# A change to a kernel

A Trainium2 kernel in raw Bass. Each change is traced through the code before it is run; then its result is given, and at the end why.

## The inputs

From the reference program:

~~~python
kernel_name = 'mk_flamingo_gated_d4_seqx_r8_5169d8'
~~~

The reference program's inputs, by name, type and shape:

~~~text
x: float32 [8, 128, 128]
ctx_1024: float32 [8, 128, 128]
g_xattn: float32 [4]
g_ffn: float32 [4]
L0_xattn_Wi_w: float32 [8, 384]
L0_xattn_Wi_b: float32 [8]
L0_xattn_Wf_w: float32 [8, 384]
L0_xattn_Wf_b: float32 [8]
L0_xattn_gn_w: float32 [128]
L0_xattn_gn_b: float32 [128]
L0_ffn_Wg: float32 [128, 8]
L0_ffn_W_in: float32 [8, 128, 512]
L0_ffn_W_out: float32 [8, 256, 128]
L1_xattn_W: float32 [128, 256]
L1_xattn_b: float32 [128]
L1_ffn_w_gate: float32 [384, 128]
L1_ffn_w_up: float32 [384, 128]
L1_ffn_w_down: float32 [128, 384]
L2_xattn_Wk1: float32 [16, 128, 8]
L2_xattn_Wv1: float32 [16, 128, 8]
L2_xattn_Wq1: float32 [16, 128, 8]
L2_xattn_Wo1: float32 [128, 128]
L2_xattn_bo1: float32 [128]
L2_xattn_Wk2: float32 [16, 128, 8]
L2_xattn_Wv2: float32 [16, 128, 8]
L2_xattn_Wq2: float32 [16, 128, 8]
L2_xattn_Wo2: float32 [128, 128]
L2_xattn_bo2: float32 [128]
L2_xattn_Wf: float32 [128, 128]
L2_xattn_bf: float32 [128]
L2_xattn_g1: float32 [128]
L2_xattn_b1: float32 [128]
L2_xattn_g2: float32 [128]
L2_xattn_b2: float32 [128]
L2_xattn_g3: float32 [128]
L2_xattn_b3: float32 [128]
L2_ffn_router_w: float32 [8, 128]
L2_ffn_w13: float32 [8, 128, 512]
L2_ffn_w2: float32 [8, 256, 128]
L3_xattn_Wq: float32 [128, 128]
L3_xattn_bq: float32 [128]
L3_xattn_Wk: float32 [128, 128]
L3_xattn_bk: float32 [128]
L3_xattn_Wv: float32 [128, 128]
L3_xattn_bv: float32 [128]
L3_xattn_Wo: float32 [128, 128]
L3_xattn_bo: float32 [128]
L3_ffn_gate_W: float32 [128, 8]
L3_ffn_W1: float32 [8, 128, 64]
L3_ffn_b1: float32 [8, 64]
L3_ffn_W2: float32 [8, 64, 128]
L3_ffn_b2: float32 [8, 128]
L3_ffn_Ws1: float32 [128, 64]
L3_ffn_bs1: float32 [64]
L3_ffn_Ws2: float32 [64, 128]
L3_ffn_bs2: float32 [128]
L3_ffn_route_scale: float32 []
~~~

## The kernel

This version passes the check below. Parts that the changes do not touch are left out, as marked.

~~~python
from contextlib import ExitStack
import concourse.bass as bass
from concourse import mybir
F32 = mybir.dt.float32
F16 = mybir.dt.float16
BF16 = mybir.dt.bfloat16
I16 = mybir.dt.int16
I32 = mybir.dt.int32
ALU = mybir.AluOpType
ACT = mybir.ActivationFunctionType
AX = mybir.AxisListType
NB = 8
P = 128
D = 128
NE = 8
F = 256
CAP = 320
I1 = 384
H0, D0 = 8, 16
HA, DA = 16, 8
SLOT0, SLOTA = 64, 32
PSUM_BANKS, BANK = 8, 512
MASKED = -1.0e30
MAGIC = 12582912.0
QMAX = 32767.0
QMAX4 = 7.0
FPS = 2
HALF = 4
CUTS = [(0, 512), (512, 1536), (1536, 2560), (2560, 3072)]
NORMS = {"x0_norm": 1e-5, "x0_group": 1e-5, "x1_norm": 1e-5, "x1_out": 1e-5, "f1_down": 1e-5, "a_wo": 1e-6,
         "b_wo": 0.25e-6, "b_f": 1e-6, "b_last": 1e-5, "x3_norm": 1e-5, "c_wo": 1e-5}
EPS = sorted(set(NORMS.values()))
NORM_OF = {"x0_z": "x0_norm", "f0_z": "x0_group", "x1_z": "x1_norm", "f1_z": "x1_out", "x2_z": "f1_down",
           "a_norm": "a_wo", "b_norm": "b_wo", "b_last": "b_f", "f2_z": "b_last", "x3_z": "x3_norm", "f3_z": "c_wo"}
Z_STAGES = ("x0_z", "f0_z", "x1_z", "f1_z", "x2_z", "f2_z", "x3_z", "f3_z")
T_STAGES = tuple(s[:2] + "_t" for s in Z_STAGES)
ATT = ["stack", "max", "again", "exp", "av", "back", "wt"]
CHAINS = {
    "n0": ["x0_norm", "x0_z", "x0_t", "x0_gate"],
    "fg": ["x0_forget"],
    "s0": ["split0"],
    "w1": ["w1"],
    "w8": ["w8_scale", "w8_units", "w8_whole", "w8_back", "w8"],
    "x0": ["x0_split", "x0_stack", "x0_score", "x0_value", "x0_back", "x0_group", "f0_z", "f0_t"],
    "r0": ["f0_route", "f0_count"],
    "rt": ["router", "scale_rows"],
# ... lines 47 to 59 left out
    "r3": ["f3_route", "f3_up", "f3_gt", "f3_gate", "f3_down", "f3_back"],
}
BATCHES = [(b, b, b // HALF) for b in range(NB)]
EXPERTS = [((e, g), e, g) for g in range(FPS) for e in range(NE)]
HALVES = [(g, 0, g) for g in range(FPS)]
ITEMS = {
    "n0": BATCHES, "x0": BATCHES, "x1": BATCHES, "x2": BATCHES, "x3": BATCHES, "ck": BATCHES, "f0": EXPERTS, "f2": EXPERTS,
    "r2": HALVES, "r3": HALVES,
    "s0": [(e, e, 0) for e in range(NE)], "so": [(e, e, 0) for e in range(NE)], "s2": [(e, e, 0) for e in range(NE)],
    "w8": [(i, i, 0) for i in range(3)], "u1": [((c, g), FPS * c + g, 0) for c in range(3) for g in range(FPS)],
}
PLACE = {
    "x0_norm": [1, 2, 3, 5, 7, 9, 11, 13], "x0_z": [4, 6, 8, 10, 12, 19, 24, 25],
    "x0_t": [14, 15, 20, 21, 26, 28, 29, 32], "x0_gate": [16, 17, 22, 23, 27, 31, 33, 34],
    "x0_split": [18, 30, 38, 45, 47, 53, 59, 66], "x0_forget": [35], "split0": [41, 72, 81, 94, 95, 103, 105, 107],
    "x0_stack": [36, 37, 42, 50, 55, 61, 67, 76], "x0_score": [39, 40, 48, 54, 60, 65, 74, 82],
    "x0_value": [43, 44, 51, 57, 63, 70, 78, 85], "x0_back": [46, 52, 58, 64, 71, 79, 83, 86],
    "x0_group": [49, 56, 62, 69, 77, 84, 90, 92], "f0_z": [68, 73, 75, 80, 88, 96, 97, 98],
    "f0_t": [87, 89, 91, 93, 99, 101, 104, 106], "w1": [100],
    "f0_up": [102, 110, 115, 118, 120, 123, 127, 131, 135, 139, 144, 149, 152, 156, 165, 172], "f0_route": [108],
    "f0_cut": [109, 113, 117, 119, 122, 126, 130, 133, 137, 140, 145, 150, 154, 163, 169, 175], "f0_count": [111],
    "router": [112], "f0_down": [114, 116, 121, 124, 125, 129, 134, 138, 143, 146, 153, 161, 162, 168, 174, 181],
    "w8_scale": [128, 136, 148], "w8_units": [132, 151, 167], "w8_whole": [141, 170, 184],
    "x1_norm": [142, 155, 158, 160, 183, 185, 187, 189], "x1_z": [147, 159, 166, 171, 186, 191, 193, 201],
    "x1_t": [157, 176, 182, 197, 202, 203, 205, 210], "w8_back": [164, 173, 226],
    "x1_out": [177, 178, 188, 199, 204, 206, 214, 215], "split2": [179, 212, 218, 221, 233, 235, 243, 251],
    "f1_z": [180, 192, 208, 209, 211, 216, 219, 223], "split_out": [190, 195, 198, 220, 227, 236, 239, 265],
# ... lines 87 to 118 left out
def schedule():
    steps = []
    for phase, names in CHAINS.items():
        items = [item for item, _, _ in ITEMS.get(phase, [(0, 0, 0)])]
        for name in names:
            steps += [(place, name, item) for place, item in zip(PLACE[name], items)]
    return [("setup", 0)] + [(name, item) for _, name, item in sorted(steps, key=lambda step: step[0])]
UNITS = {
    "setup": ["ctx0", "ctx1", "gate_w"], "w1": ["u", "bq"], "w8": ["u"], "router": ["u"],
    "x0_forget": ["csum", "at", "m"], "x0_stack": ["qk", "am"], "x0_score": ["e0", "e1", "s0", "s1"],
    "x0_value": ["u"], "x0_back": ["u"], "f0_route": ["logit"], "f0_count": ["cum", "total"], "x1_out": ["u"], "f1_scale": ["b"],
    "f1_up": ["up", "gate"], "f1_gate": ["b"], "f1_prod": ["b"], "f1_out": ["b"], "f1_down": ["u"],
    "ctx_kv": ["u"], "b_qt": ["t"], "b_q": ["q"], "b_ft": ["t"], "b_f": ["f"], "f2_route": ["logit"],
# ... lines 132 to 134 left out
}
UNITS |= {t: ["u"] for t in T_STAGES}
UNITS |= {f + "_up": ["a0", "g0", "a1", "g1"] for f in ("f0", "f2")} | {f + "_down": ["u"] for f in ("f0", "f2")}
for _m in "abc":
    UNITS |= {_m + "_kv": [] if _m == "b" else ["qkv"], _m + "_stack": ["qk"], _m + "_max": [f"s{i}" for i in range(4)],
              _m + "_again": ["q"], _m + "_exp": [f"t{i}" for i in range(4)], _m + "_av": ["av"], _m + "_back": ["back"],
              _m + "_wt": ["t"], _m + "_wo": ["wo"]}
def psum_units(stage, item):
    if stage == "x0_gate":
        return ["gates"] if item == 0 else []
    return UNITS.get(stage, [])
WARM = {
    ("setup", 0): 9, ("x0_t", 0): 2, ("x0_t", 1): 2, ("x0_t", 2): 2, ("x0_t", 3): 2, ("x0_forget", 0): 8,
    ("x0_stack", 0): 3, ("x0_value", 0): 2, ("x0_back", 0): 1, ("x0_score", 2): 1, ("x0_back", 1): 1,
    ("x0_stack", 4): 2, ("x0_value", 3): 5, ("x0_score", 4): 2, ("x0_stack", 5): 2, ("x0_value", 4): 1,
    ("x0_value", 5): 1, ("x0_back", 4): 1, ("x0_score", 6): 2, ("x0_stack", 7): 2, ("x0_value", 6): 4,
    ("x0_score", 7): 2, ("x0_back", 6): 3, ("x0_value", 7): 3, ("x0_back", 7): 5, ("f0_t", 0): 2, ("f0_t", 2): 5,
    ("f0_t", 3): 3, ("f0_t", 5): 6, ("f0_up", (0, 0)): 1, ("f0_t", 6): 2, ("f0_t", 7): 1, ("f0_route", 0): 2,
    ("f0_up", (1, 0)): 3, ("f0_count", 0): 7, ("x1_out", 1): 2, ("f0_down", (7, 1)): 1, ("x1_t", 2): 2,
    ("x1_out", 2): 1, ("ctx_kv", 0): 2, ("w8", 0): 1, ("x1_t", 3): 1, ("x1_out", 3): 4, ("x1_t", 5): 3,
    ("x1_out", 5): 3, ("x1_t", 7): 1, ("f1_t", 2): 5, ("f1_t", 3): 1, ("f1_t", 4): 4, ("f1_t", 7): 3,
    ("f1_scale", 0): 1, ("f1_up", (0, 0)): 4, ("f1_gate", 0): 5, ("ctx_kv", 1): 6, ("ctx_kv", 4): 8,
    ("ctx_kv", 5): 5, ("ctx_kv", 6): 7, ("f1_prod", 0): 4, ("f1_out", 0): 8, ("ctx_kv", 7): 1, ("x2_t", 0): 1,
    ("a_back", 5): 2, ("a_av", 7): 1, ("b_stack", 3): 1, ("b_qt", 4): 1, ("b_q", 4): 1, ("a_wt", 7): 1,
    ("b_exp", 2): 1, ("b_max", 5): 1, ("b_ft", 0): 2, ("b_wt", 2): 2, ("b_stack", 7): 3, ("b_f", 1): 2,
    ("b_exp", 5): 2, ("b_again", 6): 1, ("b_again", 7): 1, ("b_wt", 4): 1, ("b_ft", 3): 4, ("b_wt", 5): 2,
# ... lines 161 to 165 left out
class Banks:
    def __init__(self, order, psum, full, free):
        self.psum, self.full, self.free = psum, full, free
        self.place = {}
        n = 0
        for stage, item in order:
            for name in psum_units(stage, item):
                self.place[stage, item, name] = (n % PSUM_BANKS, n // PSUM_BANKS)
                n += 1
    def tile(self, *key):
        k, _ = self.place[key]
        return self.psum[:, k * BANK:(k + 1) * BANK]
    def take(self, pe, *key):
        k, turn = self.place[key]
        if turn:
            pe.wait_ge(self.free[k], turn)
        return self.psum[:, k * BANK:(k + 1) * BANK]
    def freed(self, *key):
        k, turn = self.place[key]
        return self.free[k], turn + 1
    def filled_at(self, *key):
        k, turn = self.place[key]
        return self.full[k], turn + 1
    def fill(self, ins, *key):
        ins.then_inc(self.full[self.place[key][0]], 1)
    def filled(self, eng, *key):
        k, turn = self.place[key]
        eng.wait_ge(self.full[k], turn + 1)
    def emptied(self, eng, *key):
        k, turn = self.place[key]
        eng.wait_ge(self.free[k], turn + 1)
    def get(self, eng, *key):
        self.filled(eng, *key)
        return self.tile(*key)
class Chain:
    def __init__(self, eng, own):
        self.eng, self.own, self.count, self.last = eng, own, {}, None
    def do(self, ins, sem=None):
        sem = self.own if sem is None else sem
        if isinstance(sem, tuple):
            ins.then_inc(sem[0], 1)
            self.last = sem
            return
        ins.then_inc(sem, 1)
        n = self.count[sem.name] = self.count.get(sem.name, 0) + 1
        self.last = (sem, n)
    def sync(self):
        self.eng.wait_ge(*self.last)
def bc(ap, shape):
    return ap.to_broadcast(list(shape))
def gated_stack(nc, t):
    order = schedule()
    with ExitStack() as ctx:
        def sb(name, shape, dt=F32):
            return ctx.enter_context(nc.sbuf_tensor(name, shape, dt))
        sems = {}
        def sem(name):
            if name not in sems:
                sems[name] = ctx.enter_context(nc.semaphore(name))
            return sems[name]
# ... lines 226 to 233 left out
        ident16 = sb("ident16", [P, P], F16)
# ... lines 235 to 248 left out
        phase = sb("phase", [P, 8192])
        work = sb("work", [P, 4096])
        win = stage_f32[:, :].rearrange("p (e f) -> p e f", e=NE)
        winh = {k: t_[:, 0:NE * F].bitcast(F16).rearrange("p (e f) -> p e f", e=NE) for k, t_ in split.items()}
        winl = {k: t_[:, NE * F:2 * NE * F].bitcast(F16).rearrange("p (e f) -> p e f", e=NE) for k, t_ in split.items()}
        def carve(region, *tiles):
            at_, out = 0, []
            for shape, dt in tiles:
                n = 1
                for k in shape:
                    n *= k
                words = n if dt == F32 else n // 2
                v_ = region[:, at_:at_ + words]
                if dt != F32:
                    v_ = v_.bitcast(dt)
                names = " ".join("abcd"[:len(shape)])
                if len(shape) > 1:
                    v_ = v_.rearrange(f"p ({names}) -> p {names}", **{"abcd"[i]: shape[i] for i in range(1, len(shape))})
                out.append(v_)
                at_ += words
            assert at_ <= region.shape[1]
            return out
# ... lines 271 to 317 left out
        def vec(name):
            return rows[:, vecs.index(name), :]
# ... lines 320 to 352 left out
        q_scale = sb("q_scale", [P, len(q_cols)])
        q_unit = sb("q_unit", [P, len(q_cols)])
        q_step = sb("q_step", [P, len(q_cols)])
        q_inv = sb("q_inv", [P, len(q_cols)])
        q_last = sb("q_last", [P, 1])
        qs = sb("qs", [P, NB, HA, SLOTA], F16)
        ks = sb("ks", [P, NB, HA, SLOTA], F16)
        rden = sb("rden", [P, 2, HA])
        t2 = c
        hh = t1
        acc = at
        mst, am, q0, k0, qk0, avT0, sq = carve(
            phase, ((NB * H0, SLOT0), F16), ((2, 8, P), F16), ((2, H0, SLOT0), F16),
            ((2, H0, SLOT0), F16), ((2, 8, P), F16), ((2, 2, P), F32), ((2, D), F32))
        up, gt, uq_ = carve(phase, ((3, NB * P), F32), ((3, NB * P), F32), ((3 * NB * P,), F16))
        uq = uq_.bitcast(I16)
        xq = c[:, :, :].rearrange("p b d -> p (b d)")
        pT, qkT = carve(phase, ((2, 4, 4, P), F32), ((NB, 8, P), F16))
        act, hidh, hidl = carve(work, ((2, 2, BANK), F32), ((2, 2, BANK), F16), ((2, 2, BANK), F16))
        gq = work[:, 0:1536].bitcast(I16)
        pq = work[:, 1536:3072].bitcast(I16)
        n0 = D0 + 1
        v0, ast = carve(work, ((NB, H0 * n0 + SLOTA - n0), F32), ((NB * H0, SLOT0), F16))
        at_names = ("a_wt", "b_qt", "b_wt", "b_ft", "c_wt")
        sg, *at_tiles = carve(split["f0"], ((3, NB * P), F32), *[((P,), F32)] * len(at_names))
        sgf = sg[:, :, :].rearrange("p c q -> p (c q)")
        sig32 = sgf.bitcast(I32)
        gtf = gt[:, :, :].rearrange("p c q -> p (c q)")
        h3s = [carve(split[f], ((5, BANK), F32))[0] for f in ("f0", "f2")]
        atT = dict(zip(at_names, at_tiles))
        avT, q32 = carve(wout[:, :, :, :].rearrange("p e c d -> p (e c d)"), ((2, 4, P), F32), ((2, 3, D), F32))
        q2T = cmeanB[:, HALF:NB, :].rearrange("p b q -> p (b q)").bitcast(F16).rearrange("p (n j q) -> p n j q", n=2, j=4)
        (vAw,) = carve(late, ((NB, HA * (DA + 1) + SLOTA - DA - 1), F32))
        vA = vAw[:, :, 0:HA * (DA + 1)].rearrange("p b (h d) -> p b h d", h=HA)
        (dec,) = carve(split["f2"], ((4, 4, P), F32))
        dec = dec.rearrange("p (b j) h q -> p b j h q", b=2)
        gT = cmeanB[0:2 * NE, 0:HALF, :].rearrange("p b q -> p (b q)").bitcast(F16).rearrange("p (b q) -> p b q", b=NB)
        q_of = {n: i for i, n in enumerate(q_cols)}
        def col(tile, name, n=1):
            return tile[:, q_of[name]:q_of[name] + n]
        psum = ctx.enter_context(nc.psum_tensor("psum", [P, PSUM_BANKS * BANK], F32))
# ... lines 394 to 396 left out
        def turns(*stages):
            return {o: n for n, o in enumerate(o for o in order if o[0] in stages)}
# ... lines 399 to 409 left out
        def groups(tile, n):
            return tile.rearrange("p (i g) q -> p g i q", g=n)
        def as16(tile):
            return tile.bitcast(F16)
        done = sem("stored")
# ... lines 415 to 461 left out
        for g, _, _ in loads:
            n_loads[g] = n_loads.get(g, 0) + 16
        def loaded(eng, *groups):
            for g in groups:
                eng.wait_ge(sem("loaded_" + g), n_loads[g])
        @block.sync
        def _(sp):
            with nc.allow_non_contiguous_dma(reason="weights laid out once"):
                for g, dst, src in loads:
                    if g == "win2" and dst is win:
                        sp.wait_ge(sem("win_split"), NE)
                    if g == "win2" and dst is not win:
                        sp.wait_ge(sem("wout_split"), NE)
                    sp.dma_start(dst, src).then_inc(sem("loaded_" + g), 16)
            for b in range(NB):
                if b % HALF < 2:
                    sp.wait_ge(sem("x_final"), b // HALF + 1)
                else:
                    banks.emptied(sp, "f3_back", b // HALF, "back")
                sp.dma_start(t["out"][b], x[:, b, :]).then_inc(done, 16)
            sp.wait_ge(done, 16 * NB)
        @block.gpsimd
        def _(pool):
            ch = Chain(pool, sem("pool_step"))
            def rsqrt(col, ready):
                pool.wait_ge(*ready)
                ch.do(pool.tensor_tensor(rstd[:, col:col + 1], mv[:, col, 1:2], mhalf[:, 0:1], ALU.pow), sem("rstd_ready"))
            for stage, b in order:
# ... lines 490 to 518 left out
                elif stage == "x0_split":
# ... lines 520 to 530 left out
                    if b == 0:
# ... lines 532 to 535 left out
                        ch.sync()
                    pool.wait_ge(sem("x0_z"), b + 1)
                    ch.do(pool.tensor_tensor(x[:, b, :], x[:, b, :], vec("L0_xattn_gn_b"), ALU.add), sem("x_biased"))
                elif stage == "a_exp":
# ... lines 540 to 582 left out
                elif stage in ("x2_z", "x3_z"):
                    pool.wait_ge(sem(stage), b + 1)
                    ch.do(pool.tensor_tensor(x[:, b, :], x[:, b, :], rows_of({"x2_z": "L2_xattn_b3", "x3_z": "L3_xattn_bo"}[stage]), ALU.add),
                          sem(stage + "_plus"))
                elif stage == "f3_route" and b == 0:
                    loaded(pool, "l3")
                    pool.wait_ge(sem("tg_ready"), 1)
                    ch.do(pool.tensor_tensor(bs2g[:, :], bs2[:, :], tg[:, 7:8], ALU.mult), sem("bs2g_ready"))
                    pool.wait_ge(sem("b16_high"), 1)
                    ch.do(pool.tensor_tensor(b16[:, 1, :], b32[:, :], b16[:, 0, :], ALU.subtract), sem("b16_ready"))
                elif stage == "f1_scale":
                    banks.filled(pool, "w1", 0, "u")
                    pool.wait_ge(sem("xq_ready"), 2)
                    ch.do(pool.memset(vAw[:, :, :], 0.0))
                    ch.sync()
                    ch.do(pool.memset(vA[:, :, :, DA:DA + 1], 1.0), sem("vA_ones"))
                elif stage == "x0_back":
                    pool.wait_ge(sem("hv_ready"), b + 1)
                    ch.do(pool.tensor_tensor(hr[:, b, :], hv[:, b, :], mhalf[:, :], ALU.pow), sem("hr_ready"))
                if stage in NORMS:
                    rsqrt(b, (sem("stats_ready"), norm_turn[stage, b]))
                if stage == "x0_norm" and b == HALF:
                    banks.emptied(pool, "setup", 0, "gate_w")
                    ch.do(pool.tensor_tensor(wifT[:, 1, :], wifT[:, 1, :], wifT[:, 2, :], ALU.add), sem("w_kv_ready"))
        @block.tensor
        def _(pe):
            mm_ = nc.tensor.matmul
            tr = nc.tensor.transpose
            def one(out, a, b_):
                return mm_(out, a, b_, start=True, stop=True)
            def add_bias(out, first, n=1):
                return mm_(out, minus16[:, :], bias16[:, first:first + n, :].rearrange("p i d -> p (i d)"), start=True, stop=False)
            def plus(out, a, b_):
                return mm_(out, a, b_, start=False, stop=True)
            def to_T(key, b):
                pe.wait_ge(sem(key[:2] + "_z"), b + 1)
                u = banks.take(pe, key, b, "u")
                banks.fill(tr(u[:, 0:P], z[:, b, :], ident[:, :]), key, b, "u")
            for stage, b in order:
                if stage == "setup":
                    pe.wait_ge(sem("ident_ready"), 1)
                    pe.wait_ge(sem("ident16_ready"), 2)
                for _ in range(WARM.get((stage, b), 0)):
                    u = banks.take(pe, stage, b, psum_units(stage, b)[0])
                    one(u.rearrange("p (h q) -> p h q", h=4), identb[:, :], bc(identb[:, :].unsqueeze(1), [P, 4, P]))
                if stage == "setup":
                    loaded(pe, "c")
                    for i in range(2):
                        u = banks.take(pe, "setup", 0, f"ctx{i}")
                        for j in range(4):
                            last = tr(u[:, j * P:(j + 1) * P], c[:, 4 * i + j, :], ident[:, :])
                        banks.fill(last, "setup", 0, f"ctx{i}")
                    loaded(pe, "wif")
                    u = banks.take(pe, "setup", 0, "gate_w")
                    for j in range(3):
                        last = tr(u[:, j * 2 * H0:(j + 1) * 2 * H0], wif[:, j * D:(j + 1) * D], ident[0:2 * H0, 0:2 * H0])
                    banks.fill(last, "setup", 0, "gate_w")
                elif stage == "w1":
# ... lines 641 to 660 left out
                elif stage == "x0_gate":
# ... lines 662 to 666 left out
                    o = u0[:, b * 2 * H0:(b + 1) * 2 * H0]
                    mm_(o, cT[:, b, :], wifT[:, 1, :], start=True, stop=False)
                    banks.emptied(pe, "x0_t", b, "u")
                    last = mm_(o, zT[:, b, :], wifT[:, 0, :], start=False, stop=True)
                    if b == NB - 1:
                        banks.fill(last, "x0_gate", 0, "gates")
                elif stage == "x0_forget":
                    pe.wait_ge(sem("const_ready"), 1)
                    pe.wait_ge(sem("log_forget"), 1)
# ... lines 676 to 678 left out
                    u = banks.take(pe, stage, 0, "at")
                    banks.fill(tr(u[0:NB * H0, 0:P], ga[:, :, :].rearrange("p b h -> p (b h)"), ident[:, :]), stage, 0, "at")
                    pe.wait_ge(sem("mT_ready"), 1)
                    u = banks.take(pe, stage, 0, "m")
                    banks.fill(tr(u[:, 0:NB * H0], mT[:, :], ident[0:NB * H0, 0:NB * H0]), stage, 0, "m")
                elif stage == "x0_stack":
                    if b == 0:
                        pe.wait_ge(sem("ident16_ready"), 2)
                    pe.wait_ge(sem("q0_ready"), b + 1)
                    pe.wait_ge(sem("k0_ready"), b + 1)
                    u = as16(banks.take(pe, stage, b, "qk"))
                    for i, st in enumerate((q0, k0)):
                        for j in range(4):
                            o = (4 * i + j) * P
                            last = tr(u[:, o:o + P], st[:, b % 2, 2 * j:2 * j + 2, :].rearrange("p h s -> p (h s)"), ident16[:, :])
                    banks.fill(last, stage, b, "qk")
                    u = as16(banks.take(pe, stage, b, "am"))
                    pe.wait_ge(sem("am_ready"), 1)
                    for i, st in enumerate((ast, mst)):
                        for j in range(4):
                            h = b * H0 + 2 * j
                            o = (4 * i + j) * P
                            last = tr(u[:, o:o + P], st[:, h:h + 2, :].rearrange("p h s -> p (h s)"), ident16[:, :])
                    banks.fill(last, stage, b, "am")
                elif stage == "x0_score":
                    if b == 0:
                        pe.wait_ge(sem("ident16_ready"), 2)
                    banks.emptied(pe, "x0_stack", b, "am")
                    us = [banks.take(pe, stage, b, f"e{g}") for g in range(2)]
                    for g in range(2):
                        mm_(us[g], identb[:, :], maskT[:, :, :].rearrange("p h q -> p (h q)"), start=True, stop=False)
                    for j in range(4):
                        for g in range(2):
                            r = 64 * g
                            last = mm_(us[g][:, j * P:(j + 1) * P], am[r:r + 6, b % 2, j, :], am[r:r + 6, b % 2, 4 + j, :],
                                       start=False, stop=(j == 3))
                            if j == 3:
                                banks.fill(last, stage, b, f"e{g}")
                    banks.emptied(pe, "x0_stack", b, "qk")
                    us = [banks.take(pe, stage, b, f"s{g}") for g in range(2)]
                    for j in range(4):
                        for g in range(2):
                            r = 64 * g
                            last = one(us[g][:, j * P:(j + 1) * P], qk0[r:r + 48, b % 2, 4 + j, :], qk0[r:r + 48, b % 2, j, :])
                            if j == 3:
                                banks.fill(last, stage, b, f"s{g}")
                elif stage == "x0_value":
                    pe.wait_ge(sem("v0_ready"), b + 1)
                    u = banks.take(pe, stage, b, "u")
                    for g in range(2):
                        banks.emptied(pe, "x0_score", b, f"s{g}")
                        for j in range(4):
                            h = 2 * j + g
                            last = one(u[32 * j:32 * j + SLOTA, g * P:(g + 1) * P], v0[:, b, h * n0:h * n0 + SLOTA], dec[:, b % 2, g, j, :])
                    banks.fill(last, stage, b, "u")
                elif stage == "x0_back":
                    banks.emptied(pe, "x0_value", b, "u")
                    u = banks.take(pe, stage, b, "u")
                    for g in range(2):
                        last = tr(u[:, g * P:(g + 1) * P], avT0[:, b % 2, g, :], ident[:, :])
                    banks.fill(last, stage, b, "u")
                elif stage in ("f0_route", "f2_route", "f3_route"):
                    w = {"f0_route": wg0, "f2_route": routerT, "f3_route": wg3}[stage]
                    if stage == "f2_route" and b == 0:
                        banks.emptied(pe, "router", 0, "u")
                    if stage == "f3_route":
                        loaded(pe, "l3")
                    own = range(NB) if stage == "f0_route" else range(HALF * b, HALF * (b + 1))
                    u = banks.take(pe, stage, b, "logit")
# ... lines 748 to 980 left out
        def _(act_):
            ch = Chain(act_, sem("act_step"))
            A = nc.scalar.activation
            def heads(src):
                return src.rearrange("p (h d) -> p h d", h=HA)
            def twice(out, src, signal=None):
                ch.do(A(out, bc(src.unsqueeze(2), [P, HA, 2, DA]), ACT.Copy), signal)
            def copy_free(stage, b, name, out, view, room=None):
                u = banks.get(act_, stage, b, name)
                if room is not None:
                    act_.wait_ge(*room)
                ch.do(A(out, view(u), ACT.Copy), banks.freed(stage, b, name))
            for stage, b in order:
# ... lines 994 to 1027 left out
                elif stage in ("split0", "split2"):
                    f = "f0" if stage == "split0" else "f2"
                    if b == 0:
                        loaded(act_, *(("win", "wout") if f == "f0" else ("win2",)))
                        if f == "f2":
                            banks.filled(act_, "x0_value", NB - 1, "u")
                    if f == "f0":
                        ch.do(A(wout16[:, 0, b, :, :], wout[:, b, :, :], ACT.Copy))
                    ch.do(A(winh[f][:, b, :], win[:, b, :], ACT.Copy), sem("win_high"))
                elif stage == "split_out":
                    if b == 0:
                        loaded(act_, "win2")
                        banks.filled(act_, "f0_down", list(down_turn)[NE * FPS - 1][1], "u")
                    ch.do(A(wout16[:, 0, b, :, :], wout[:, b, :, :], ACT.Copy), sem("wout_high"))
                elif stage in ("f0_cut", "f2_cut"):
                    n = up_turn[stage[:2] + "_up", b]
                    for k in range(2):
                        banks.emptied(act_, stage[:2] + "_up", b, f"g{k}")
                        if n >= 2 and k == 0:
                            banks.filled(act_, *list(down_turn)[n - 2], "u")
                        ch.do(A(hidh[:, n % 2, k, :], act[:, n % 2, k, :], ACT.Copy), sem("hid_high"))
                elif stage == "x0_forget":
                    act_.wait_ge(sem("abs_f"), 1)
                    ch.do(A(ga[:, :, :], ga[:, :, :], ACT.Exp, scale=-1.0))
                    ch.sync()
                    ch.do(A(gb[:, :, :], ga[:, :, :], ACT.Ln, bias=1.0), sem("softplus"))
                    banks.emptied(act_, stage, 0, "m")
                    ch.do(A(floor[:, :, :], gb[:, :, :], ACT.Exp, scale=-1.0), sem("floor_ready"))
                elif stage == "x0_stack":
                    copy_free(stage, b, "qk", qk0[:, b % 2, :, :], lambda u: as16(u).rearrange("p (s q) -> p s q", s=8),
                              banks.filled_at("x0_score", b - 2, "s1") if b >= 2 else None)
                    copy_free(stage, b, "am", am[:, b % 2, :, :], lambda u: as16(u).rearrange("p (s q) -> p s q", s=8))
                elif stage == "x0_score":
                    for j in range(2):
                        u = banks.get(act_, stage, b, f"e{j}")
                        if b >= 2 and j == 0:
                            banks.filled(act_, "x0_value", b - 2, "u")
                        ch.do(A(dec[:, b % 2, j, :, :], u.rearrange("p (h q) -> p h q", h=4), ACT.Exp), banks.freed(stage, b, f"e{j}"))
                elif stage == "x0_value":
                    copy_free(stage, b, "u", avT0[:, b % 2, :, :], lambda u: u[:, 0:2 * P].rearrange("p (g q) -> p g q", g=2),
                              banks.filled_at("x0_back", b - 2, "u") if b >= 2 else None)
                elif stage == "x0_back":
                    u = banks.get(act_, stage, b, "u")[:, 0:2 * P].rearrange("p (g j r) -> p g j r", g=2, j=4)
                    if b >= 2:
                        act_.wait_ge(sem("hv_ready"), b - 1)
                    ch.do(A(sq[:, b % 2, :].rearrange("p (g j d) -> p g j d", g=2, j=4), u[:, :, :, 0:D0], ACT.Square), sem("sq_ready"))
                elif stage in ("f0_route", "f2_route", "f3_route"):
                    bs = slice(0, NB) if stage == "f0_route" else slice(HALF * b, HALF * (b + 1))
                    if stage == "f3_route":
                        u = banks.get(act_, stage, b, "logit")[:, 0:HALF * NE].rearrange("p (b e) -> p b e", b=HALF)
                        ch.do(A(pr[:, bs, :], u, ACT.Exp, scale=-1.0), banks.freed(stage, b, "logit"))
                    else:
                        banks.emptied(act_, stage, b, "logit")
                        ch.do(A(pr[:, bs, :], lg[:, bs, :], ACT.Exp), sem("route_exp"))
                    if stage == "f3_route" and b == 0:
                        loaded(act_, "l3")
                        ch.do(A(b16[:, 0, :], b32[:, :], ACT.Copy), sem("b16_high"))
                elif stage == "f3_gt":
                    copy_free(stage, b, "gt", gT[:, 4 * b:4 * b + 4, :], lambda u: as16(u)[0:2 * NE, 0:BANK].rearrange("p (b q) -> p b q", b=4))
                elif stage in ("f0_up", "f2_up"):
                    e, g = b
# ... lines 1089 to 1122 left out
                elif stage in ("a_kv", "b_kv", "c_kv"):
                    m = stage[0]
                    if m == "a" and b == 0:
                        act_.wait_ge(sem("stacks_filled"), 1)
                        act_.wait_ge(sem("vA_ones"), 1)
                    if m == "b":
# ... lines 1129 to 1179 left out
        def _(dve):
            ch = Chain(dve, sem("dve_step"))
            v = nc.vector
            tt, ts, stt = v.tensor_tensor, v.tensor_scalar, v.scalar_tensor_tensor
            def free_of(*key):
                return banks.freed(*key)
            def get(stage, b, name):
                return banks.get(dve, stage, b, name)
            def norm_stats(stage, src, b):
                st_ = stats[:, EPS.index(NORMS[stage]), norm_turn[stage, b] % 2, :]
                ch.do(v.bn_stats(st_[:, 0:6], src))
                ch.sync()
                ch.do(v.bn_aggr(mv[:, b, :], st_), sem("stats_ready"))
            def normalise(stage, out, src, b, signal):
                turn = norm_turn[NORM_OF[stage], b]
                dve.wait_ge(sem("rstd_ready"), turn)
                ch.do(ts(out, src, mv[:, b, 0:1], rstd[:, b:b + 1], ALU.subtract, ALU.mult), signal)
            def affine(stage, out, src, b, tmp, gain, plus, signal):
                dve.wait_ge(sem("rstd_ready"), norm_turn[NORM_OF[stage], b])
                ch.do(stt(tmp, src, mv[:, b, 0:1], gain, ALU.subtract, ALU.mult))
                ch.sync()
                ch.do(stt(out, tmp, rstd[:, b:b + 1], plus, ALU.mult, ALU.add), signal)
            def twice(out, src, n):
                ch.do(v.tensor_copy(out, bc(src.unsqueeze(2), [P, n, 2, src.shape[-1]])))
            def low(b, src, i, signal=None):
                st = (qs, ks)[i][:, b, :, :]
                lo = 2 if i == 0 else 1
                ch.do(tt(st[:, :, lo * DA:(lo + 1) * DA], src.rearrange("p (h d) -> p h d", h=HA), st[:, :, 0:DA], ALU.subtract), signal)
            def pick(i, bs, nb):
                ch.sync()
                ch.do(v.tensor_reduce(top[:, bs, 0], eq[:, bs, :], AX.X, ALU.max))
                ch.sync()
                ch.do(tt(oh[:, i, bs, :], eq[:, bs, :], bc(top[:, bs, :], [P, nb, NE]), ALU.is_equal),
                      sem("oh_ready") if i and nb == NB else None)
            def largest(values, bs, nb):
                ch.sync()
                ch.do(v.tensor_reduce(top[:, bs, 0], values, AX.X, ALU.max))
                ch.sync()
                ch.do(tt(eq[:, bs, :], values, bc(top[:, bs, :], [P, nb, NE]), ALU.is_equal))
                ch.sync()
                ch.do(tt(eq[:, bs, :], eq[:, bs, :], rank[:, bs, :], ALU.mult))
            def second(bs, nb):
                ch.sync()
                ch.do(stt(p2[:, bs, :], oh[:, 0, bs, :], -3.0e38, pr[:, bs, :], ALU.mult, ALU.add))
                largest(p2[:, bs, :], bs, nb)
                pick(1, bs, nb)
            def global_max(stage, n):
                u = get(stage, 0, "b")[:, 0:n * P].rearrange("p (c q) -> p c q", c=n)
                ch.do(v.tensor_reduce(gmax[:, 0:n], u, AX.X, ALU.max), free_of(stage, 0, "b"))
                dve.wait_ge(*free_of(stage, 0, "b"))
            def scale_of(name, n, signal):
                s_, un, st_, iv = (col(t_, name, n) for t_ in (q_scale, q_unit, q_step, q_inv))
                ch.do(ts(s_, gmax[:, 0:n], st_[:, 0:1], 1e-12, ALU.mult, ALU.max))
                ch.sync()
                ch.do(v.reciprocal(iv, s_))
                ch.sync()
                ch.do(tt(iv, iv, un, ALU.mult), signal)
                ch.sync()
            def unit_of(name, n):
                ch.do(ts(col(q_step, name, n), col(q_unit, name, n), 1.0 / QMAX, None, ALU.mult))
            for stage, b in order:
                if stage == "setup":
                    ch.do(v.memset(ast.rearrange("p h s -> p (h s)").bitcast(F32), 0.0))
                    ch.do(v.memset(magic[:, :], MAGIC))
                    ch.do(v.memset(unmagic[:, :], -MAGIC))
                    ch.do(v.memset(stats[:, :, :, 6:8], 0.0))
                    for i, eps in enumerate(EPS):
                        ch.do(v.memset(stats[:, i, :, 8:9], eps * D))
                    ch.do(v.memset(ones[:, :], 1.0), sem("ones_ready"))
                elif stage == "x0_split":
                    if b == 0:
                        ch.do(v.memset(mst.rearrange("p h s -> p (h s)").bitcast(F32), 0.0))
                        ch.do(v.memset(q0[:, :, :, 3 * D0:SLOT0], 0.0))
                        ch.do(v.memset(k0[:, :, :, 3 * D0:SLOT0], 0.0), sem("stack_zeros"))
                        ch.sync()
                        ch.do(v.memset(ast[:, :, 3:6], 1.0))
                        ch.do(v.memset(mst[:, :, 0:3], 1.0))
                        ch.do(v.memset(qs[:, :, :, 3 * DA:4 * DA], 0.0))
                        ch.do(v.memset(ks[:, :, :, 3 * DA + 1:4 * DA], 0.0))
                        ch.do(v.memset(ks[:, :, :, 3 * DA:3 * DA + 1], 1.0), sem("stacks_filled"))
                    qq = q0[:, b % 2, :, :]
                    zb = z[:, b, :].rearrange("p (h d) -> p h d", h=H0)
                    if b >= 2:
                        banks.filled(dve, "x0_stack", b - 2, "qk")
                    dve.wait_ge(sem("x0_z"), b + 1)
                    twice(qq[:, :, 0:2 * D0].rearrange("p h (s d) -> p h s d", d=D0), zb, H0)
                    ch.sync()
                    ch.do(tt(qq[:, :, 2 * D0:3 * D0], zb, qq[:, :, 0:D0], ALU.subtract), sem("q0_ready"))
                elif stage == "w1":
                    ch.do(v.tensor_reduce(cmean[:, :], cT[:, :, :], AX.X, ALU.add))
                    ch.sync()
                    ch.do(ts(cmean[:, :], cmean[:, :], 1.0 / P, None, ALU.mult))
# ... lines 1272 to 1275 left out
                elif stage in ("w8_scale", "w8_units", "w8_whole", "w8_back"):
                    w = wq8[:, b, :, :].rearrange("p c (n k) -> p (c n) k", k=32)
                    ch.sync()
                    if stage == "w8_scale":
                        loaded(dve, "l1")
                        ch.do(v.tensor_reduce(w8s[:, b, :], w, AX.X, ALU.max, apply_absolute_value=True))
                        ch.sync()
# ... lines 1283 to 1289 left out
                    else:
                        ch.do(tt(w, w, bc(w8s[:, b, :].unsqueeze(2), [P, 12, 32]), ALU.mult), sem("w8_ready"))
                elif stage == "x0_norm":
                    if b == 0:
                        loaded(dve, "x")
                    norm_stats(stage, x[:, b, :], b)
                elif stage in ("x1_norm", "x3_norm"):
                    norm_stats(stage, x[:, b, :], b)
                elif stage in Z_STAGES:
                    normalise(stage, z[:, b, :], x[:, b, :], b, sem(stage))
                    if stage == "f1_z":
                        ch.sync()
                        ch.do(v.tensor_reduce(part[:, 0, b:b + 1], z[:, b, :], AX.X, ALU.max, apply_absolute_value=True))
                elif stage == "x0_forget":
                    u = get("x0_gate", 0, "gates")[:, 0:2 * NB * H0].rearrange("p (b g) -> p b g", b=NB)
                    loaded(dve, "x0")
                    ch.do(tt(gi[:, :, :], u[:, :, 0:H0], bc(ifb[:, 0:H0].unsqueeze(1), [P, NB, H0]), ALU.add))
                    ch.do(tt(gf[:, :, :], u[:, :, H0:2 * H0], bc(ifb[:, H0:2 * H0].unsqueeze(1), [P, NB, H0]), ALU.add),
                          free_of("x0_gate", 0, "gates"))
                    ch.sync()
                    ch.do(stt(ga[:, :, :], gf[:, :, :], -1.0, gf[:, :, :], ALU.mult, ALU.max), sem("abs_f"))
                    dve.wait_ge(sem("softplus"), 1)
                    ch.do(stt(gf[:, :, :], gf[:, :, :], 0.0, gb[:, :, :], ALU.min, ALU.subtract), sem("log_forget"))
                    u = get(stage, 0, "csum")[:, 0:NB * H0].rearrange("p (b h) -> p b h", b=NB)
                    ch.do(v.tensor_copy(cs[:, :, :], u))
                    ch.do(tt(ga[:, :, :], gi[:, :, :], u, ALU.subtract), free_of(stage, 0, "csum"))
                    u = get(stage, 0, "at")
                    ch.do(v.tensor_copy(aT[:, :], u[0:NB * H0, 0:P]), free_of(stage, 0, "at"))
                    ch.sync()
                    ch.do(v.tensor_tensor_scan(mT[:, :], aT[:, :], aT[:, :], -3.0e38, ALU.max, ALU.max), sem("mT_ready"))
                    def rest(s2, st, o, signal):
                        ch.sync()
                        ch.do(v.tensor_copy(st[:, :, o + 1], s2))
                        ch.sync()
                        ch.do(tt(st[:, :, o + 2], s2, st[:, :, o + 1], ALU.subtract), signal)
                    s2 = ga[:, :, :].rearrange("p b h -> p (b h)")
                    ch.do(v.tensor_copy(ast[:, :, 0], s2))
                    ch.sync()
                    ch.do(tt(s2, s2, ast[:, :, 0], ALU.subtract))
                    rest(s2, ast, 0, None)
                    u = get(stage, 0, "m")[:, 0:NB * H0]
                    s2 = mm[:, :, :].rearrange("p b h -> p (b h)")
                    ch.do(ts(mst[:, :, 3], u, -1.0, None, ALU.mult))
                    ch.sync()
                    ch.do(stt(s2, u, -1.0, mst[:, :, 3], ALU.mult, ALU.subtract))
                    ch.do(tt(gb[:, :, :], cs[:, :, :], u.rearrange("p (b h) -> p b h", b=NB), ALU.add), free_of(stage, 0, "m"))
                    rest(s2, mst, 3, sem("am_ready"))
                elif stage == "x0_score":
                    for j in range(2):
                        banks.emptied(dve, stage, b, f"e{j}")
                        u = get(stage, b, f"s{j}").rearrange("p (h q) -> p h q", h=4)
                        ch.do(stt(dec[:, b % 2, j, :, :], u, D0 ** -0.5, dec[:, b % 2, j, :, :], ALU.mult, ALU.mult),
                              free_of(stage, b, f"s{j}"))
                elif stage == "x0_gate":
                    if b == NB - 1:
                        ch.do(v.tensor_reduce(cm[:, :], c[:, :, :].rearrange("p b (h d) -> p (b h) d", d=D0), AX.X, ALU.add))
                        ch.sync()
                        ch.do(ts(cm[:, :], cm[:, :], 1.0 / D0, None, ALU.mult), sem("cm_ready"))
                elif stage == "x0_back":
                    dve.wait_ge(sem("sq_ready"), b + 1)
                    u = banks.tile(stage, b, "u")[:, 0:2 * P].rearrange("p (g j r) -> p g j r", g=2, j=4)
                    n2 = nrm[:, b % 2, :].rearrange("p (g j) -> p g j", g=2)
                    if b == 0:
                        dve.wait_ge(sem("floor_ready"), 1)
                        ch.do(ts(floor[:, :, :], floor[:, :, :], 1e-6, None, ALU.add))
                        ch.sync()
                    ch.do(v.tensor_reduce(n2, u[:, :, :, D0:n0], AX.X, ALU.max, apply_absolute_value=True))
                    ch.sync()
                    ch.do(stt(n2, n2, 1e-6, floor[:, b, :].rearrange("p (j g) -> p g j", g=2), ALU.add, ALU.max))
# ... lines 1359 to 1363 left out
                elif stage == "x0_group":
                    if b == 0:
                        dve.wait_ge(sem("tg_ready"), 1)
                    u = banks.tile("x0_back", b, "u")[:, 0:2 * P].rearrange("p (g j r) -> p g j r", g=2, j=4)
                    dve.wait_ge(sem("hr_ready"), b + 1)
                    ch.do(tt(hh[:, b, :].rearrange("p (j g d) -> p g j d", g=2, d=D0), u[:, :, :, 0:D0],
                             bc(hr[:, b, :].rearrange("p (g j) -> p g j", g=2).unsqueeze(3), [P, 2, 4, D0]), ALU.mult), free_of("x0_back", b, "u"))
                    ch.sync()
                    ch.do(tt(hh[:, b, :], hh[:, b, :], vec("L0_xattn_gn_w"), ALU.mult))
# ... lines 1373 to 1539 left out
                elif stage in ("a_kv", "b_kv", "c_kv"):
# ... lines 1541 to 1544 left out
                    else:
                        u = banks.tile(stage, b, "qkv")
                        low(b, u[:, 0:D], 0)
                        low(b, u[:, D:2 * D] if m == "a" else ctx_kv[:, b, 2, :], 1, free_of(stage, b, "qkv"))
                elif stage == "b_q":
                    dve.wait_ge(sem("b_q_high"), b + 1)
                    low(b, banks.tile(stage, b, "q")[:, 0:D], 0, free_of(stage, b, "q"))
# ... lines 1552 to 1606 left out
_INS = ["x", "ctx_1024", "g_xattn", "g_ffn", "L0_xattn_Wi_w", "L0_xattn_Wi_b", "L0_xattn_Wf_w", "L0_xattn_Wf_b",
# ... lines 1608 to 1615 left out
def kernel(**inputs):
# ... lines 1617 to 1622 left out
    for name in _INS:
# ... lines 1624 to 1627 left out
        tensors[name] = nc.dram_tensor(f"in_{name}", a.shape, _mybir.dt.from_np(a.dtype), kind="ExternalInput").ap()
    tensors["out"] = nc.dram_tensor("out", (8, 128, 128), _mybir.dt.float32, kind="ExternalOutput").ap()
# ... lines 1630 to 1633 left out
~~~

## The check

Each version is built for the chip and then run in the instruction-level simulator with its race detector on. The run must end, and the outputs must be finite and agree with the reference within bounds. A version can fail by a data race, a semaphore race, a deadlock, NaN or inf, wrong values, a read of memory that it has not written, or a refusal by the build. The simulator fills memory that was never written with NaN and refuses most reads of bytes that still belong to an earlier tile.

## Change 1, to the kernel above

~~~diff
--- before.py
+++ after.py
@@ -69,9 +69,9 @@
     "w8": [(i, i, 0) for i in range(3)], "u1": [((c, g), FPS * c + g, 0) for c in range(3) for g in range(FPS)],
 }
 PLACE = {
-    "x0_norm": [1, 2, 3, 5, 7, 9, 11, 13], "x0_z": [4, 6, 8, 10, 12, 19, 24, 25],
-    "x0_t": [14, 15, 20, 21, 26, 28, 29, 32], "x0_gate": [16, 17, 22, 23, 27, 31, 33, 34],
-    "x0_split": [18, 30, 38, 45, 47, 53, 59, 66], "x0_forget": [35], "split0": [41, 72, 81, 94, 95, 103, 105, 107],
+    "x0_norm": [1, 2, 3, 5, 7, 9, 11, 13], "x0_z": [4, 6, 8, 10, 12, 14, 15, 16],
+    "x0_t": [17, 18, 21, 22, 25, 26, 29, 30], "x0_gate": [19, 20, 23, 24, 27, 28, 31, 32],
+    "x0_split": [33, 34, 38, 45, 47, 53, 59, 66], "x0_forget": [35], "split0": [41, 72, 81, 94, 95, 103, 105, 107],
     "x0_stack": [36, 37, 42, 50, 55, 61, 67, 76], "x0_score": [39, 40, 48, 54, 60, 65, 74, 82],
     "x0_value": [43, 44, 51, 57, 63, 70, 78, 85], "x0_back": [46, 52, 58, 64, 71, 79, 83, 86],
     "x0_group": [49, 56, 62, 69, 77, 84, 90, 92], "f0_z": [68, 73, 75, 80, 88, 96, 97, 98],
@@ -144,8 +144,8 @@
         return ["gates"] if item == 0 else []
     return UNITS.get(stage, [])
 WARM = {
-    ("setup", 0): 9, ("x0_t", 0): 2, ("x0_t", 1): 2, ("x0_t", 2): 2, ("x0_t", 3): 2, ("x0_forget", 0): 8,
-    ("x0_stack", 0): 3, ("x0_value", 0): 2, ("x0_back", 0): 1, ("x0_score", 2): 1, ("x0_back", 1): 1,
+    ("setup", 0): 9, ("x0_t", 0): 2, ("x0_t", 1): 2, ("x0_t", 2): 2, ("x0_t", 3): 2, ("x0_forget", 0): 14,
+    ("x0_stack", 0): 6, ("x0_value", 0): 2, ("x0_back", 0): 1, ("x0_score", 2): 1, ("x0_back", 1): 1,
     ("x0_stack", 4): 2, ("x0_value", 3): 5, ("x0_score", 4): 2, ("x0_stack", 5): 2, ("x0_value", 4): 1,
     ("x0_value", 5): 1, ("x0_back", 4): 1, ("x0_score", 6): 2, ("x0_stack", 7): 2, ("x0_value", 6): 4,
     ("x0_score", 7): 2, ("x0_back", 6): 3, ("x0_value", 7): 3, ("x0_back", 7): 5, ("f0_t", 0): 2, ("f0_t", 2): 5,
@@ -362,7 +362,7 @@
         hh = t1
         acc = at
         mst, am, q0, k0, qk0, avT0, sq = carve(
-            phase, ((NB * H0, SLOT0), F16), ((2, 8, P), F16), ((2, H0, SLOT0), F16),
+            phase, ((NB * H0, SLOTA), F16), ((2, 4, P), F16), ((2, H0, SLOT0), F16),
             ((2, H0, SLOT0), F16), ((2, 8, P), F16), ((2, 2, P), F32), ((2, D), F32))
         up, gt, uq_ = carve(phase, ((3, NB * P), F32), ((3, NB * P), F32), ((3 * NB * P,), F16))
         uq = uq_.bitcast(I16)
@@ -372,7 +372,7 @@
         gq = work[:, 0:1536].bitcast(I16)
         pq = work[:, 1536:3072].bitcast(I16)
         n0 = D0 + 1
-        v0, ast = carve(work, ((NB, H0 * n0 + SLOTA - n0), F32), ((NB * H0, SLOT0), F16))
+        v0, ast = carve(work, ((NB, H0 * n0 + SLOTA - n0), F32), ((NB * H0, SLOTA), F16))
         at_names = ("a_wt", "b_qt", "b_wt", "b_ft", "c_wt")
         sg, *at_tiles = carve(split["f0"], ((3, NB * P), F32), *[((P,), F32)] * len(at_names))
         sgf = sg[:, :, :].rearrange("p c q -> p (c q)")
@@ -601,9 +601,10 @@
                     ch.do(pool.tensor_tensor(hr[:, b, :], hv[:, b, :], mhalf[:, :], ALU.pow), sem("hr_ready"))
                 if stage in NORMS:
                     rsqrt(b, (sem("stats_ready"), norm_turn[stage, b]))
-                if stage == "x0_norm" and b == HALF:
+                if stage == "x0_norm" and b == NB - 1:
                     banks.emptied(pool, "setup", 0, "gate_w")
                     ch.do(pool.tensor_tensor(wifT[:, 1, :], wifT[:, 1, :], wifT[:, 2, :], ALU.add), sem("w_kv_ready"))
+                    ch.do(pool.memset(mst.rearrange("p h s -> p (h s)").bitcast(F32), 0.0), sem("mst_zeros"))
         @block.tensor
         def _(pe):
             mm_ = nc.tensor.matmul
@@ -695,10 +696,10 @@
                     u = as16(banks.take(pe, stage, b, "am"))
                     pe.wait_ge(sem("am_ready"), 1)
                     for i, st in enumerate((ast, mst)):
-                        for j in range(4):
-                            h = b * H0 + 2 * j
-                            o = (4 * i + j) * P
-                            last = tr(u[:, o:o + P], st[:, h:h + 2, :].rearrange("p h s -> p (h s)"), ident16[:, :])
+                        for j in range(2):
+                            h = b * H0 + 4 * j
+                            o = (2 * i + j) * P
+                            last = tr(u[:, o:o + P], st[:, h:h + 4, :].rearrange("p h s -> p (h s)"), ident16[:, :])
                     banks.fill(last, stage, b, "am")
                 elif stage == "x0_score":
                     if b == 0:
@@ -709,8 +710,8 @@
                         mm_(us[g], identb[:, :], maskT[:, :, :].rearrange("p h q -> p (h q)"), start=True, stop=False)
                     for j in range(4):
                         for g in range(2):
-                            r = 64 * g
-                            last = mm_(us[g][:, j * P:(j + 1) * P], am[r:r + 6, b % 2, j, :], am[r:r + 6, b % 2, 4 + j, :],
+                            r = 64 * (j % 2) + 32 * g
+                            last = mm_(us[g][:, j * P:(j + 1) * P], am[r:r + 6, b % 2, j // 2, :], am[r:r + 6, b % 2, 2 + j // 2, :],
                                        start=False, stop=(j == 3))
                             if j == 3:
                                 banks.fill(last, stage, b, f"e{g}")
@@ -1056,7 +1057,7 @@
                 elif stage == "x0_stack":
                     copy_free(stage, b, "qk", qk0[:, b % 2, :, :], lambda u: as16(u).rearrange("p (s q) -> p s q", s=8),
                               banks.filled_at("x0_score", b - 2, "s1") if b >= 2 else None)
-                    copy_free(stage, b, "am", am[:, b % 2, :, :], lambda u: as16(u).rearrange("p (s q) -> p s q", s=8))
+                    copy_free(stage, b, "am", am[:, b % 2, :, :], lambda u: as16(u)[:, 0:4 * P].rearrange("p (s q) -> p s q", s=4))
                 elif stage == "x0_score":
                     for j in range(2):
                         u = banks.get(act_, stage, b, f"e{j}")
@@ -1248,15 +1249,12 @@
                     ch.do(v.memset(ones[:, :], 1.0), sem("ones_ready"))
                 elif stage == "x0_split":
                     if b == 0:
-                        ch.do(v.memset(mst.rearrange("p h s -> p (h s)").bitcast(F32), 0.0))
                         ch.do(v.memset(q0[:, :, :, 3 * D0:SLOT0], 0.0))
                         ch.do(v.memset(k0[:, :, :, 3 * D0:SLOT0], 0.0), sem("stack_zeros"))
                         ch.sync()
                         ch.do(v.memset(ast[:, :, 3:6], 1.0))
+                        dve.wait_ge(sem("mst_zeros"), 1)
                         ch.do(v.memset(mst[:, :, 0:3], 1.0))
-                        ch.do(v.memset(qs[:, :, :, 3 * DA:4 * DA], 0.0))
-                        ch.do(v.memset(ks[:, :, :, 3 * DA + 1:4 * DA], 0.0))
-                        ch.do(v.memset(ks[:, :, :, 3 * DA:3 * DA + 1], 1.0), sem("stacks_filled"))
                     qq = q0[:, b % 2, :, :]
                     zb = z[:, b, :].rearrange("p (h d) -> p h d", h=H0)
                     if b >= 2:
@@ -1308,6 +1306,9 @@
                           free_of("x0_gate", 0, "gates"))
                     ch.sync()
                     ch.do(stt(ga[:, :, :], gf[:, :, :], -1.0, gf[:, :, :], ALU.mult, ALU.max), sem("abs_f"))
+                    ch.do(v.memset(qs[:, :, :, 3 * DA:4 * DA], 0.0))
+                    ch.do(v.memset(ks[:, :, :, 3 * DA + 1:4 * DA], 0.0))
+                    ch.do(v.memset(ks[:, :, :, 3 * DA:3 * DA + 1], 1.0), sem("stacks_filled"))
                     dve.wait_ge(sem("softplus"), 1)
                     ch.do(stt(gf[:, :, :], gf[:, :, :], 0.0, gb[:, :, :], ALU.min, ALU.subtract), sem("log_forget"))
                     u = get(stage, 0, "csum")[:, 0:NB * H0].rearrange("p (b h) -> p b h", b=NB)
~~~

### Trace

1. The hunks in order.
- PLACE: `x0_z`, `x0_t`, `x0_gate` and `x0_split` get new positions in 14 to 34.
- WARM: `x0_forget` goes from 8 to 14 and `x0_stack` 0 from 3 to 6.
- `carve(phase…)`: `mst` becomes [64, SLOTA] and `am` [2, 4, P].
- `carve(work…)`: `ast` becomes [64, SLOTA].
- Pool: the `wifT` add moves from `x0_norm` 4 to 7, and a new `mst` memset signals `mst_zeros`.
- PE `x0_stack`: two transposes of four heads per side.
- PE `x0_score`: `r = 64 * (j % 2) + 32 * g`, slots `j // 2` and `2 + j // 2`.
- ACT: the `am` copy takes 512 fp16 columns.
- DVE `x0_split`: the `mst` zero memset and the `qs`/`ks` memsets leave, and a wait on `mst_zeros` enters.
- DVE `x0_forget`: the `qs`/`ks` memsets arrive, with `stacks_filled`.

2. Do the new places stay distinct and causal? The old rows used 14–34 apart from the split tail. The new ones use z 14–16, t 17, 18, 21, 22, 25, 26, 29, 30, gate 19, 20, 23, 24, 27, 28, 31, 32, split 33, 34. That is each number once. `x0_norm` 7 is at 13, `x0_z` 7 at 16, `x0_t` 7 at 30 and `x0_gate` 7 at 32, before `x0_forget` at 35. Producers precede consumers.

3. Do the PSUM banks move? Setup takes units 0, 1, 2; `x0_t` 0 and 1 take 3 and 4; `gates`, at place 19, takes 5; `x0_t` 2 and 3 take 6 and 7; `x0_t` 4 to 7 take banks 0 to 3 on turn 1. The old order also had two `x0_t` before `x0_gate` 0, so the map is the same. `take` waits on `free[k]` from `self.place`, which is computed from the same order. Nothing shifts.

4. Is extra warming harmless? `x0_forget` warms `csum`, the first name in its unit list, and `x0_stack` warms `qk`. Each warm call goes through `banks.take`, and the real write follows on the same PE queue before `fill`. The reader waits on `filled`, so it cannot see the warm product.

5. The Pool move. `w_kv_ready` now comes at place 13, and its use by `x0_gate` is at 19 or later; the PE lines that wait are left out, but the earlier position of the Pool work gives no cycle. Pool waits there on `setup gate_w` being emptied, which depends only on setup. The Pool memset has an fp32 view of `mst`: 64·32 fp16 = 1024 words, in SBUF, legal. No printed earlier use of `phase` precedes it.

6. Who orders the zeros against the ones and the rest? DVE does `dve.wait_ge(sem("mst_zeros"), 1)` before `v.memset(mst[:, :, 0:3], 1.0)`. Later `mst[:, :, 3]`, 4 and 5 come after it on DVE. The semaphore has one increment and threshold 1. Pool reaches it at 13 without needing DVE's `x0_split`; DVE's `x0_norm` 7 and its statistics are before it. No deadlock. `ast` zeros from setup precede `ast[:, :, 3:6]`, with the `ch.sync()` on the later `k0` memset between.

7. The moved `qs`/`ks` memsets. They touch neither `ga`, `gf` nor `gb`, so the abs-to-softplus chain stands. `abs_f` has already been signalled, so ACT's `Exp` runs meanwhile. The printed consumer of `stacks_filled` is `a_kv`, much later. Other waits may lie in omitted Pool lines; one at `x0_split` would still be met at 35, because DVE's path to that memset needs gates and `x0_z` only. Every slot the old code filled is still filled.

8. Layout in `phase` and `work`. The words are now `mst` 1024, `am` 512, then `q0` 512, `k0` 512, `qk0` 1024, `avT0` 512, `sq` 256: everything moves down and stays inside 8192. `ast` needs 1024 after `v0`'s 8·151 = 1208, inside 4096. Later tenants such as `up` and `act` are written after the x0 phase has fed the residual they depend on. No new overlap inside the x0 phase.

9. Head indices. For batch b, transpose j takes heads 8b+4j to 8b+4j+3, with 4·32 = 128 columns, into column (2i+j)·128. The copy reads 512 columns, which are all filled. Head 2j+g should be at slot j//2 and row 32·(2·(j%2)+g): j=0,g=1 gives row 32 head 1; j=1,g=0 gives row 64 head 2; j=3,g=1 gives slot 1, row 96, head 7. The formula gives exactly these. Rows r..r+5 hold the three values and three ones on both sides. Values are right, and row starts 32 and 96 are legal per the Trainium skill's tensor page. The slot `b % 2` reuse of `am` still follows ACT's wait on `x0_score` b−2 `s1`, issued after the `e` matmuls.

10. Which row tile writes which bank? Before, `r = 64 * g` and `us[g]`: bank `e0` only from row 0, bank `e1` only from row 64. Now the order is
- j=0: r=0 into `e0`, r=32 into `e1`
- j=1: r=64 into `e0`, r=96 into `e1`
- j=2: r=0 into `e0`, r=32 into `e1`
- j=3: r=64 into `e0`, r=96 into `e1`.

So each bank is written alternately by two different row tiles, 128 fp32 columns each, over all four quadrants of output partitions.

11. Does anything order r=0 into `e0` and r=64 into `e0`? Between them is only the r=32 matmul into `e1`, and no semaphore wait. The Trainium skill on PSUM says different row tiles may not access one bank at the same time, that software must synchronise them, and that such writes into one bank × quadrant raise a collision at four or more columns. Its tensor page says tiles in distinct row groups start about 4 ns apart, while 128 columns take at least 53 ns. Disjoint columns do not help, since the conflict is by bank. FIFO start order of the PE does not close it.

12. Is the identity matmul a separator? `mm_(us[g], identb…)` spans all rows but comes once, before the j loop. The `s` matmuls after still use `r = 64 * g` with one row tile per bank. So the break is confined to the `e` banks, in every batch from `x0_score` 0 on.

13. Weighing: scheduling, semaphores, layout and head mapping close. What stays open is the pair of unsynchronised row tiles in one PSUM bank, created by the new `r`. It is present from the first batch. If the check treats PE matmuls as strictly sequential, the numbers come out right and the version would pass. The Trainium skill does not say how the simulator treats this case. The forecast is a PSUM bank conflict at `x0_score` 0, with considerable doubt.

Verdict before the run: it fails with a data race (chance of passing: 50 in 100).

### Result

The version failed with a data race.

~~~text
RaceCondition: Single-core race (core 0)
READ(c) without proper synchronization with prior op WRITE(c) that updates loaded_c to 16, but this READ only waited on loaded_c >= 0. The prior op is SDMA packets on HWDGE queue of SP (qSPDynamicHW) engines 0,1,2,3,4,5,6,7,8,9,10,11,12,13,14,15 (#1 on engine 0).
Prior Instruction I-53 :  SP DMACopy out=[dt.float32@c_set:[[1024, 128], [128, 8], [1, 128]]] in=[dt.float32@in_ctx_1024_set:[[128, 128], [16384, 8], [1, 128]]] queue=qSPDynamicHW mode=Copy oob_is_err=True cce_op=AluOpType.bypass single_packet=False ant_dge_precooked=True  update:S[loaded_c]+=16
Current Instruction I-7687 : DVE TensorReduce out=[dt.float32@cm_set:[[64, 128], [1, 64]]] in=[dt.float32@c_set:[[1024, 128], [16, 64], [1, 16]]] op=AluOpType.add axis=AxisListType.X  update:S[dve_step]++1
~~~

## Trying a fix

The message pairs I-53, SP's load of `c`, which raises `loaded_c` to 16, with I-7687, DVE's reduce of `c` into `cm` at `x0_gate` 7. DVE's known wait on `loaded_c` is 0. Before the change, Pool waited for `gate_w` to be emptied at `x0_norm` 4. PE fills `gate_w` after waiting for `c`, so Pool's `rstd_ready` for batches 5 to 7 carried that order to DVE's `x0_z`. The change moves Pool's wait behind the `rsqrt` of `x0_norm` 7. The new `mst_zeros` wait would carry the order, but it stands at `x0_split` 0, place 33, after the reduce at place 32. DVE needs its own wait before the reduce, its only printed direct read of `c`. A wait there keeps both the new places and Pool's later work.

~~~diff
--- before.py
+++ after.py
@@ -1344,4 +1344,5 @@
                 elif stage == "x0_gate":
                     if b == NB - 1:
+                        loaded(dve, "c")
                         ch.do(v.tensor_reduce(cm[:, :], c[:, :, :].rearrange("p b (h d) -> p (b h) d", d=D0), AX.X, ALU.add))
                         ch.sync()
~~~

`loaded(dve, "c")` waits for the full count of the load, so the reduce follows every packet. SP issues that load without needing DVE's `x0_gate`, so no cycle arises, and no space or increment is added. The remaining risk is a second fault: the row tiles at 0 and 64 that share bank `e0`, those at 32 and 96 that share `e1`, or an order lost in left-out lines. Passing is more likely than not. Chance of passing: 75 in 100.

The patched version failed with a data race.

~~~text
PsumBankConflict: PSUM bank conflict (core 0): PE WRITE(psum) and the earlier PE WRITE(psum) both use PSUM bank 3, partitions 0-31, and nothing orders them: the earlier instruction is PE instruction #102 and engine PE is only synchronized with PE instructions through #87. PSUM collision: two Tensor Engine matmuls from different row tiles (stationary operands at SBUF partitions 0 and 64, tiling mode 32x128) write the same PSUM bank quadrant (partitions 0-127 and 0-127) without ordering. The PE array runs different row tiles of one tiling mode concurrently; on trn2 this is NRT error 1004 (PSUM_COLLISION) at 4 or more fp32 columns per matmul and silently wrong sums at 1-2 columns. Order the two with a semaphore wait, or put them on different banks. (neuron-cc's scheduler fences such pairs, in a pass concourse does not run; Tile serializes the accesses to each PSUM bank.)
[cut]
~~~

### A second try, on top of the first

The first fault is gone; the message now shows another one that it hid, which steps 10 and 11 of the trace had found. Bank 3 is `e0` of `x0_score` 0: 19 units precede it in the order, and 19 modulo 8 is 3. The new `r` sends j=0 and j=2 from row 0, and j=1 and j=3 from row 64, into that bank. The detector knows PE to be ordered only through #87, while the earlier write is #102. `e1`, with rows 32 and 96, has the same slip. A repair that keeps both row tiles in a bank must complete a bank's first row tile before its second one writes. Running j as 0, 2, 1, 3 leaves one change of tile per bank. Each bank's j=2 matmul increments `e_rows`, and PE waits for both increments before j=1. The four-head layout stays.

~~~diff
--- before.py
+++ after.py
@@ -709,9 +709,13 @@
                     for g in range(2):
                         mm_(us[g], identb[:, :], maskT[:, :, :].rearrange("p h q -> p (h q)"), start=True, stop=False)
-                    for j in range(4):
+                    for j in (0, 2, 1, 3):
+                        if j == 1:
+                            pe.wait_ge(sem("e_rows"), 2 * (b + 1))
                         for g in range(2):
                             r = 64 * (j % 2) + 32 * g
                             last = mm_(us[g][:, j * P:(j + 1) * P], am[r:r + 6, b % 2, j // 2, :], am[r:r + 6, b % 2, 2 + j // 2, :],
                                        start=False, stop=(j == 3))
+                            if j == 2:
+                                last.then_inc(sem("e_rows"), 1)
                             if j == 3:
                                 banks.fill(last, stage, b, f"e{g}")
~~~

Each batch adds two increments, and the wait for 2 * (b + 1) therefore covers both banks' row-0 or row-32 matmuls. Both increments precede the wait on PE, so it cannot deadlock. j=3 stays last, so `stop` and `fill` keep their meaning, and the columns stay disjoint after the identity matmul. One more semaphore is used. A further fault hidden in left-out lines is the main risk; passing is likely. Chance of passing: 86 in 100.

The patched version passed the check.

The runs confirm both edits: the `c` message went after the first, the bank conflict after the second; neither was run on a chip. The patch cures both faults and keeps the four-head layout, the new places and Pool's later work. PE now waits in every batch until the first row tiles of both banks are done. The line that frees `gate_w` is left out, so the old path from the load of `c` through Pool to DVE rests in part on that line. No other printed place shows either slip.

## Why change 1 failed

The deciding rule for `c` is in the Trainium skill's DMA page: only the full semaphore count shows that all the data has landed. A chip could therefore compute `cm` from stale `c`; not run.

For the `e` banks the rule is in its PSUM page: software must order two row tiles of one tiling mode that write one bank and quadrant. Before the change each `e` bank had a single row tile, from `r = 64 * g`.

The trace in hindsight. The trace forecast a failure for a fault that is real but was not the one reported first. Steps 10 and 11 hold, as the second run shows; the lost edge to `c` was missed.

Step 5, "the earlier position of the Pool work", is false against the old code: the add moves later, from place 7 to 13, and that breaks the edge.

Step 7, "needs gates and `x0_z` only", is false: `mst_zeros` and `loaded(dve, "x0")` come before that memset too.

Step 13, "scheduling, semaphores, layout and head mapping close", is false, since the `c` edge was open. Its "the version would pass" is false for the same reason, however the check treats PE matmuls. The doubt it kept about the row tiles is settled: the check does report them, and the patched version orders them.

To carry over. When a wait is moved later on one engine or stages are reordered, list every read on other engines that relied on that wait indirectly, here a DMA-loaded buffer read with no load wait of its own. A first message does not clear a second suspect: different row tiles of one tiling mode that newly write the same quadrant of one PSUM bank need their own order.
